# A change to a kernel

A Trainium2 kernel in Tile. Each change is traced through the code before it is run; then its result is given, and at the end why.

## The inputs

From the reference program:

~~~python
kernel_name = 'mk_conv_preact_d2_conv_nchw512_fcde54'
def setup_inputs(seed: int = 0):
    np.random.seed(seed)
    _w = jnp.asarray
    def _rec_inputs():
        import jax
        import jax.numpy as jnp
        _gk = jax.random.key(seed)
        x = -0.0002928 + 1 * jax.random.normal(jax.random.fold_in(_gk, 1), (8, 512, 32, 32), jnp.float32)
        return x
    x = _rec_inputs()
    def _L0_conv_setup():
        import jax, jax.numpy as jnp
        import numpy as np
        N_GROUPS = 32
        N_HEADS = 8
        GN_EPS = 1e-05
        key = jax.random.key(seed)
        k1, k2, k3 = jax.random.split(key, 3)
        B, C, H, W = (8, 512, 32, 32)
        x = jax.random.normal(k1, (B, C, H, W), dtype=jnp.float32)
        gn_w = jnp.ones((C,), dtype=jnp.float32)
        gn_b = jnp.zeros((C,), dtype=jnp.float32)
        qkv_w = jax.random.normal(k2, (3 * C, C), dtype=jnp.float32) * 0.02
        qkv_b = jnp.zeros((3 * C,), dtype=jnp.float32)
        proj_w = jax.random.normal(k3, (C, C), dtype=jnp.float32) * 0.02
        proj_b = jnp.zeros((C,), dtype=jnp.float32)
        return {'x': x, 'gn_w': gn_w, 'gn_b': gn_b, 'qkv_w': qkv_w, 'qkv_b': qkv_b, 'proj_w': proj_w, 'proj_b': proj_b}
    _L0_conv_all = _L0_conv_setup()
    _L0_conv_in = {k: v for k, v in _L0_conv_all.items() if k in ('gn_w', 'gn_b', 'qkv_w', 'qkv_b', 'proj_w', 'proj_b', )}
    del _L0_conv_all
    def _L1_conv_setup():
        import jax, jax.numpy as jnp
        import numpy as np
        B, C, H, W = (4, 512, 32, 32)
        HEADS = 8
        EPS = 1e-05
        key = jax.random.key(seed)
        ks = jax.random.split(key, 9)
        s = 1.0 / np.sqrt(C)
        return {'x': jax.random.normal(ks[0], (B, C, H, W), dtype=jnp.float32), 'w_q': jax.random.normal(ks[1], (C, C), dtype=jnp.float32) * s, 'w_k': jax.random.normal(ks[2], (C, C), dtype=jnp.float32) * s, 'w_v': jax.random.normal(ks[3], (C, C), dtype=jnp.float32) * s, 'w_head': jax.random.normal(ks[4], (HEADS, HEADS), dtype=jnp.float32) * (1.0 / np.sqrt(HEADS)), 'in_gamma': jnp.ones((HEADS,), dtype=jnp.float32) + 0.1 * jax.random.normal(ks[5], (HEADS,), dtype=jnp.float32), 'in_beta': 0.1 * jax.random.normal(ks[6], (HEADS,), dtype=jnp.float32), 'w_proj': jax.random.normal(ks[7], (C, C), dtype=jnp.float32) * s, 'b_proj': 0.02 * jax.random.normal(ks[8], (C,), dtype=jnp.float32)}
    _L1_conv_all = _L1_conv_setup()
    _L1_conv_in = {k: v for k, v in _L1_conv_all.items() if k in ('w_q', 'w_k', 'w_v', 'w_head', 'in_gamma', 'in_beta', 'w_proj', 'b_proj', )}
    del _L1_conv_all
    return {
        "x": x,
        "L0_conv_gn_w": _L0_conv_in["gn_w"],
        "L0_conv_gn_b": _L0_conv_in["gn_b"],
        "L0_conv_qkv_w": _L0_conv_in["qkv_w"],
        "L0_conv_qkv_b": _L0_conv_in["qkv_b"],
        "L0_conv_proj_w": _L0_conv_in["proj_w"],
        "L0_conv_proj_b": _L0_conv_in["proj_b"],
        "L1_conv_w_q": _L1_conv_in["w_q"],
        "L1_conv_w_k": _L1_conv_in["w_k"],
        "L1_conv_w_v": _L1_conv_in["w_v"],
        "L1_conv_w_head": _L1_conv_in["w_head"],
        "L1_conv_in_gamma": _L1_conv_in["in_gamma"],
        "L1_conv_in_beta": _L1_conv_in["in_beta"],
        "L1_conv_w_proj": _L1_conv_in["w_proj"],
        "L1_conv_b_proj": _L1_conv_in["b_proj"],
    }
~~~

## The kernel

This version passes the check below. Parts that the changes do not touch are left out, as marked.

~~~python
from contextlib import ExitStack
import concourse.bass as bass
import concourse.tile as tile
from concourse import mybir
from concourse.bass import ts
from concourse.masks import make_identity
from concourse._compat import with_exitstack
F32 = mybir.dt.float32
I32 = mybir.dt.int32
AF = mybir.ActivationFunctionType
ALU = mybir.AluOpType
AX = mybir.AxisListType
PSUM = bass.MemoryType.PSUM
DRAM = bass.MemoryType.DRAM
ENG = mybir.EngineType
P = 128
GN_CH = 16
EPS = 1e-5
Z_MAX, RZ_MAX = 1e17, 1e10
class Agenda:
    def __init__(self):
        self.work = {}
    def at(self, slot, fn):
        self.work.setdefault(slot, []).append(fn)
    def run(self, slot):
        for fn in self.work.pop(slot, []):
# ... lines 27 to 34 left out
):
    nc = tc.nc
    B, C, T = x_d.shape
# ... lines 38 to 41 left out
    D = C // H
    NCC = C // P
    NT = T // P
    FB = 512
    NFB = T // FB
    S0 = float(1.0 / (D ** 0.25))
    S1 = float(D ** -0.5)
    const = ctx.enter_context(tc.tile_pool(name="g_const", bufs=1))
# ... lines 50 to 54 left out
    stat = ctx.enter_context(tc.tile_pool(name="g_stat", bufs=2))
# ... lines 56 to 58 left out
    ps_a = ctx.enter_context(tc.tile_pool(name="g_ps_a", bufs=2, space=PSUM))
    def load_x(chunks):
        tiles = []
# ... lines 62 to 71 left out
    gnw = column("gnw", gn_w)
    gnb = column("gnb", gn_b)
    qkvb = column("qkvb", qkv_b)
# ... lines 75 to 86 left out
    for half in range(2):
        rows = slice(half * D, (half + 1) * D)
        nc.vector.tensor_copy(whs[rows], whv[rows, half])
# ... lines 90 to 95 left out
    w0 = weights("w0", qkv_wT)
# ... lines 97 to 103 left out
    ones = const.tile([P, P], F32, tag="ones", name="ones")
    nc.vector.memset(ones, 1.0)
    epst = const.tile([P, 1], F32, tag="epst", name="epst")
    nc.vector.memset(epst, EPS)
# ... lines 108 to 120 left out
    pbq = ps_a.tile([P, FB], F32, tag="acc", name="pbq")
    for oc in range(2 * NCC):
        for c in range(NCC):
            nc.tensor.matmul(
                pbq[:, oc : oc + 1], w0[:, c, ts(oc, P)], gnb[:, c : c + 1],
                start=(c == 0), stop=(c == NCC - 1),
            )
    nc.vector.tensor_add(bqk, pbq[:, : 2 * NCC], qkvb[:, : 2 * NCC])
    nc.vector.tensor_scalar_mul(bqk, bqk, S0)
    pbv = ps_a.tile([P, FB], F32, tag="acc", name="pbv")
    for c in range(NCC):
        gb = stat.tile([P, P], F32, tag="gb", name=f"gb_{c}")
        nc.vector.tensor_scalar_mul(gb, ones, gnb[:, c : c + 1])
        nc.tensor.matmul(
            pbv, gb, w0[:, c, 2 * C : 3 * C], start=(c == 0), stop=(c == NCC - 1)
        )
    nc.vector.tensor_add(bv, pbv, bv)
    def group_stats(x, nm):
# ... lines 139 to 144 left out
        means = stat.tile([P, NCC], F32, tag="means", name=f"means_{nm}")
        nc.vector.tensor_copy(means, mv[:, :, 0])
        pm = ps_a.tile([P, FB], F32, tag="acc", name=f"pm_{nm}")
        nc.tensor.matmul(pm[:, :NCC], gavg, means, start=True, stop=True)
        gm = stat.tile([P, NCC], F32, tag="gm", name=f"gm_{nm}")
        nc.vector.tensor_copy(gm, pm[:, :NCC])
        dm = stat.tile([P, NCC], F32, tag="dm", name=f"dm_{nm}")
        nc.vector.tensor_sub(dm, means, gm)
# ... lines 153 to 155 left out
        pv = ps_a.tile([P, FB], F32, tag="acc", name=f"pv_{nm}")
        nc.tensor.matmul(pv[:, :NCC], gavg, sq, start=True, stop=True)
        var = stat.tile([P, NCC], F32, tag="var", name=f"var_{nm}")
        nc.vector.tensor_copy(var, pv[:, :NCC])
        return gm, dm, var, inv_std(var, f"g_{nm}")
    def inv_std(var, nm):
        sd = stat.tile([P, var.shape[1]], F32, tag="sd", name=f"sd_{nm}")
        nc.scalar.activation(sd, var, AF.Sqrt, bias=epst)
        r = stat.tile([P, var.shape[1]], F32, tag="rstd", name=f"rstd_{nm}", bufs=4)
        nc.vector.reciprocal(r, sd)
        return r
    def normalize(dst, x, mean, scale):
        for c in range(NCC):
            nc.vector.tensor_scalar(
                dst[:, c], x[c], mean[:, c : c + 1], scale[:, c : c + 1],
                ALU.subtract, ALU.mult,
            )
    def project(w, o0, rhs, nm, evacuate):
        for oc in range(NCC):
            for f in range(NFB):
                ps = ps_a.tile([P, FB], F32, tag="acc", name=f"{nm}_{oc}_{f}")
# ... lines 177 to 183 left out
    def project_v(w, o0, n, v, nm, bias):
        for tk in range(NT):
            ps = ps_a.tile([P, FB], F32, tag="acc", name=f"{nm}_{tk}")
# ... lines 187 to 191 left out
            if bias is not None:
                nc.vector.tensor_add(v[:, tk], ps[:, :C], bias)
            elif tk % 2:
                nc.scalar.copy(v[:, tk], ps[:, :C])
            else:
                nc.vector.tensor_copy(v[:, tk], ps[:, :C])
    def attention(nm, groups, scores, weighted, squares=None):
        work = [(gi, h, i, j) for gi, (h, js) in enumerate(groups) for i, j in enumerate(js)]
        waiting = []
        aT = {}
        def back(gi, h, i, j, e):
# ... lines 203 to 205 left out
            for half in range(2):
# ... lines 207 to 210 left out
                dst = aT[gi][:, ts(half, n4), i]
                if half:
                    nc.scalar.copy(dst, pt)
                else:
                    nc.vector.tensor_copy(dst, pt)
            if i == len(js) - 1:
                weighted(gi, h, js, aT.pop(gi))
        for gi, h, i, j in work:
            ps = ps_s.tile([P, T], F32, tag="sc", name=f"sc_{nm}_{h}_{j}")
# ... lines 220 to 223 left out
            z = nmpool.tile([P, 1], F32, tag="z", name=f"z_{nm}_{h}_{j}")
            nc.scalar.activation(e, ps, AF.Exp, bias=mx, accum_out=z)
# ... lines 226 to 228 left out
            if squares is not None:
                nc.vector.tensor_mul(squares[:, H + h, j : j + 1], z, rz)
                junk = epool.tile([P, T], F32, tag="junk", name=f"junk_{nm}_{h}_{j}", bufs=1)
                nc.scalar.activation(
                    junk, e, AF.Square, accum_out=squares[:, h, j : j + 1]
# ... lines 234 to 239 left out
    gm, _, var, r1 = group_stats(x, f"0")
    v2 = stat.tile([P, NCC], F32, tag="v2", name=f"v2")
    nc.vector.tensor_mul(v2, var, r1)
    nc.vector.tensor_mul(v2, v2, r1)
    r2 = inv_std(v2, f"gg")
    sc = stat.tile([P, NCC], F32, tag="sc", name=f"scale")
    nc.vector.tensor_mul(sc, r1, r2)
    nc.vector.tensor_mul(sc, sc, gnw)
    n = act.tile([P, NCC, T], F32, tag="n", name=f"n0")
    normalize(n, x, gm, sc)
# ... lines 250 to 252 left out
    def evac_qk(dst, off):
        def go(oc, f, ps):
            bias = bqk[:, off + oc : off + oc + 1]
            if f % 2:
                nc.scalar.activation(dst[:, oc, ts(f, FB)], ps, AF.Identity, bias=bias, scale=S0)
            else:
                nc.vector.tensor_scalar(dst[:, oc, ts(f, FB)], ps, S0, bias, ALU.mult, ALU.add)
        return go
    project(w0, 0, n, f"pq0", evac_qk(q, 0))
    project(w0, C, n, f"pk0", evac_qk(k, NCC))
    project_v(w0, 2 * C, n, v, f"pv0", bv)
    normalize(n, x, gm, r1)
    def scores0(h, j, ps):
        r = slice((h % 2) * D, (h % 2) * D + D)
# ... lines 267 to 271 left out
    def weighted0(gi, h, js, aT):
        r = slice((h % 2) * D, (h % 2) * D + D)
        w = len(js) * P
        pa = ps_a.tile([P, FB], F32, tag="acc", name=f"pa0_{gi}")
        for c in range(NT):
            nc.tensor.matmul(
                pa[r, :w], v[:, c, ts(h, D)], aT[:, c].rearrange("p i q -> p (i q)"),
                start=(c == 0), stop=(c == NT - 1),
            )
        dst = n[r, h // 2, js[0] * P : js[0] * P + w]
        nc.vector.tensor_add(dst, pa[r, :w], dst)
# ... lines 283 to 286 left out
    def residual(bias):
        def go(oc, f, ps):
            dst = x[oc][:, ts(f, FB)]
            nc.vector.scalar_tensor_tensor(dst, ps, bias[:, oc : oc + 1], dst, ALU.add, ALU.add)
        return go
    project(wp0, 0, n, f"pp0", residual(pb0))
    gm, dm, _, r1 = group_stats(x, f"1")
    y = act.tile([P, NCC, T], F32, tag="n", name=f"y1")
    normalize(y, x, gm, r1)
# ... lines 296 to 299 left out
    def evac_q(oc, f, ps):
        src = ps.rearrange("p (i j) -> p j i", j=NT)
        dst = q[:, oc, :, ts(f, fi)]
        if f % 2:
            nc.scalar.copy(dst, src)
        else:
            nc.vector.tensor_copy(dst, src)
    def evac_k(oc, f, ps):
        if f % 2:
            nc.scalar.copy(k[:, oc, ts(f, FB)], ps)
# ... lines 310 to 315 left out
    nc.vector.tensor_mul(ys, dm, r1)
    nc.vector.tensor_scalar_mul(ys, ys, float(T))
    pvs = ps_a.tile([P, FB], F32, tag="acc", name=f"pvs")
    for h in range(H):
        for half in range(2):
            for c in range(NCC):
                nc.tensor.matmul(
                    pvs[half * D : half * D + D, h : h + 1],
                    wv[:, c, ts(h, D)], ys[:, c : c + 1],
# ... lines 325 to 329 left out
    squares = stat.tile([P, 2 * H, NT], F32, tag="squares", name=f"squares")
    pairs = [(0, 2), (1, 3), (4, 6), (5, 7)]
    qs = {}
    def scores1(g, j, ps):
        js = next(p for p in pairs if j in p)
        i = js.index(j)
        if i == 0:
            t = qspool.tile([P, NCC, 2, P], F32, tag="qs", name=f"qs_{g}_{j}")
            for c in range(NCC):
                nc.gpsimd.tensor_scalar(
                    t[:, c], q[:, c, js[0] : js[1] + 1 : 2], whs[:, g, c : c + 1], S1,
                    ALU.mult, ALU.mult,
# ... lines 342 to 349 left out
    def weighted1(gi, h, js, aT):
        r = slice((js[0] % 2) * D, (js[0] % 2) * D + D)
        pa = ps_a.tile([P, 2, P], F32, tag="acc", name=f"pa1_{gi}", padded_shape=[P, 4, P])
        for c in range(NT):
            nc.tensor.matmul(
                pa[r], v[:, c, ts(h, D)], aT[:, c],
# ... lines 356 to 358 left out
    attention(
        f"l1", [(g, p) for g in range(H) for p in pairs], scores1, weighted1, squares
    )
    red = stat.tile([P, 2 * H], F32, tag="red", name=f"red")
    nc.vector.reduce_sum(red, squares, axis=AX.X)
    pr = ps_a.tile([P, FB], F32, tag="acc", name=f"pr")
    nc.tensor.matmul(pr[:, : 2 * H], ones, red, start=True, stop=True)
# ... lines 366 to 368 left out
    var = stat.tile([P, H], F32, tag="ivar", name=f"ivar")
    nc.vector.tensor_mul(var, mean, mean)
    nc.vector.tensor_sub(var, mom[:, :H], var)
    a = inv_std(var, f"i")
# ... lines 373 to 377 left out
    for h in range(H):
        nc.vector.tensor_scalar(
            o[:, :, h], o[:, :, h], a[:, h : h + 1], cv[:, h : h + 1], ALU.mult, ALU.add
# ... lines 381 to 406 left out
):
    nc = tc.nc
    B, C, T = x_d.shape
    H = w_head.shape[0]
    D = C // H
    NCC = C // P
    NT = T // P
    FB = 512
    NFB = T // FB
    S0 = float(1.0 / (D ** 0.25))
    S1 = float(D ** -0.5)
    NR = 8
    Q8 = D // H
    const = ctx.enter_context(tc.tile_pool(name="const", bufs=1))
# ... lines 421 to 432 left out
    gnw = column("gnw", gn_w)
    gnb = column("gnb", gn_b)
    qkvb = column("qkvb", qkv_b)
# ... lines 436 to 443 left out
    ones = const_tile("ones", [P, P])
    nc.vector.memset(ones, 1.0)
# ... lines 446 to 462 left out
    with tc.tile_pool(name="ps_w", bufs=1, space=PSUM) as ps_w:
# ... lines 464 to 487 left out
    def rsqrt(pool, v, nm, w, steps=3):
        def t(s, dt=F32):
            return pool.tile([P, w], dt, tag=f"rs{s}_{w}", name=f"rs{s}_{nm}")
        sh = t("i", I32)
        nc.vector.tensor_scalar(sh, v.bitcast(I32), 1, None, ALU.arith_shift_right)
        g = t("g", I32)
        nc.vector.tensor_scalar(g, sh, -1.0, float(0x5F3759DF), ALU.mult, ALU.add)
        y = g.bitcast(F32)
        hv = t("h")
        nc.vector.tensor_scalar_mul(hv, v, -0.5)
        for s in range(steps):
            u = t("u")
            nc.vector.tensor_mul(u, y, y)
            nc.vector.tensor_mul(u, u, hv)
            yn = t(f"y{s}")
            nc.vector.scalar_tensor_tensor(yn, u, 1.5, y, ALU.add, ALU.mult)
            y = yn
        return y
    class GroupStats:
        def __init__(self, pool, psum, mv, nm, keep=3):
            self.keep = keep
            self.pool, self.psum, self.mv, self.nm = pool, psum, mv, nm
            self.w = mv.shape[1]
        def tile(self, tag, bufs=None):
            return self.pool.tile([P, self.w], F32, tag=tag, name=f"{tag}_{self.nm}", bufs=bufs)
        def means(self):
            self.m = self.tile("gs_m")
            nc.vector.tensor_copy(self.m, self.mv[:, :, 0])
            self.pm = self.psum(f"pm_{self.nm}")
            nc.tensor.matmul(self.pm[:, :self.w], gavg, self.m, start=True, stop=True)
        def squares(self):
            self.gm = self.tile("gs_gm", self.keep)
            nc.vector.tensor_copy(self.gm, self.pm[:, :self.w])
            self.dm = self.tile("gs_dm", self.keep)
            nc.vector.tensor_sub(self.dm, self.m, self.gm)
            sq = self.tile("gs_sq")
            nc.vector.tensor_mul(sq, self.dm, self.dm)
            nc.vector.tensor_add(sq, sq, self.mv[:, :, 1])
            self.pv = self.psum(f"pv_{self.nm}")
            nc.tensor.matmul(self.pv[:, :self.w], gavg, sq, start=True, stop=True)
        def root(self):
            self.var = self.tile("gs_var")
            nc.vector.tensor_copy(self.var, self.pv[:, :self.w])
            ve = self.tile("gs_ve")
            nc.vector.tensor_scalar_add(ve, self.var, EPS)
            y = rsqrt(self.pool, ve, self.nm, self.w)
            self.r1 = self.tile("gs_r1", self.keep)
            nc.vector.tensor_copy(self.r1, y)
    def channel_stats(pool, x, mv, nm):
        bn = pool.tile([P, NFB, 6], F32, tag="bn", name=f"bn_{nm}")
        for f in range(NFB):
            nc.vector.bn_stats(bn[:, f], x[:, ts(f, FB)])
        nc.vector.bn_aggr(mv, bn.rearrange("p f s -> p (f s)"))
    with ExitStack() as l0:
        xpool = l0.enter_context(tc.tile_pool(name="xpool", bufs=2))
        wpool = l0.enter_context(tc.tile_pool(name="wpool", bufs=1))
        act = l0.enter_context(tc.tile_pool(name="act", bufs=1))
        epool = l0.enter_context(tc.tile_pool(name="epool", bufs=7))
        zpool = l0.enter_context(tc.tile_pool(name="zpool", bufs=2))
        stat = l0.enter_context(tc.tile_pool(name="stat", bufs=2))
        ps_s = l0.enter_context(tc.tile_pool(name="ps_s", bufs=2, space=PSUM))
        ps_a = l0.enter_context(tc.tile_pool(name="ps_a", bufs=1, space=PSUM))
        def small_psum(nm):
            return ps_a.tile([P, FB], F32, tag="small", name=nm)
        def score_psum(nm):
            return ps_s.tile([P, 2, FB], F32, tag="s", name=nm)
        def load_x(b):
            tiles = []
            for c in range(NCC):
                t = xpool.tile([P, T], F32, tag=f"x{c}", name=f"x_{b}_{c}")
                nc.sync.dma_start(out=t, in_=x_d[b, ts(c, P), :])
                tiles.append(t)
            return tiles
        xs = {0: load_x(0)}
        def load_weights(t, src, o0, o1):
            for c in range(NCC):
                nc.scalar.dma_start(out=t[:, c, o0:o1], in_=src[ts(c, P), o0:o1])
        w0 = wpool.tile([P, NCC, 3 * C], F32, tag="w0", name="w0")
        wp0 = wpool.tile([P, NCC, C], F32, tag="wp0", name="wp0")
        for part in (1, 2, 0):
# ... lines 568 to 600 stand in the diff
                    channel_stats(stat, xs[b][c], mv[:, c], f"0_{b}_{c}")
            else:
                sums = stat.tile([P, 2, NCC], F32, tag="xsum", name=f"xsum_{b}")
                neg = stat.tile([P, NCC], F32, tag="xneg", name=f"xneg_{b}")
                def first(c):
                    junk = zpool.tile([P, T], F32, tag="junk", name=f"junk0_{b}_{c}", bufs=1)
                    nc.scalar.activation(
                        junk, xs[b][c], AF.Identity, accum_out=sums[:, 0, c : c + 1]
                    )
                def second(c):
                    junk = zpool.tile([P, T], F32, tag="junk", name=f"junk1_{b}_{c}", bufs=1)
                    nc.scalar.activation(
                        junk, xs[b][c], AF.Square, bias=neg[:, c : c + 1],
                        accum_out=sums[:, 1, c : c + 1],
                    )
                def moments(m):
                    nc.vector.tensor_scalar_mul(mv[:, :, m], sums[:, m], 1.0 / T)
                    if m == 0:
                        nc.vector.tensor_scalar_mul(neg, sums[:, 0], -1.0 / T)
                for c in range(NCC):
                    agenda.at(slot + 2 * c, lambda c=c: first(c))
                    agenda.at(slot + 10 + 2 * c, lambda c=c: second(c))
                agenda.at(slot + 8, lambda: moments(0))
                agenda.at(slot + 18, lambda: moments(1))
            agenda.at(slot + 20, gs.means)
            agenda.at(slot + 22, gs.squares)
            agenda.at(slot + 24, scale)
        def bias_xa(b):
            gs = st0[b]
# ... lines 630 to 659 stand in the diff
                if scale is None:
                    nc.scalar.copy(dst, ps)
                else:
                    nc.scalar.activation(dst, ps, AF.Identity, bias=bias, scale=scale)
            else:
                if scale is None:
                    nc.vector.tensor_copy(dst, ps)
                else:
                    nc.vector.tensor_scalar(dst, ps, scale, bias, ALU.mult, ALU.add)
        def channels(w, o0, rhs, nm, oc):
            ps = score_psum(f"{nm}_{oc}")
            for f in range(NFB):
                for c in range(NCC):
                    nc.tensor.matmul(
                        ps[:, f], w[:, c, o0 + oc * P : o0 + (oc + 1) * P],
                        rhs[:, c, ts(f, FB)],
                        start=(c == 0), stop=(c == NCC - 1),
                    )
            return ps
        def qk0(b, which, oc):
            tiles, o0 = (q_t, 0) if which == "q" else (k_t, NCC)
            if oc == 0:
                tiles[b] = act.tile([P, NCC, T], F32, tag=which, name=f"{which}0_{b}")
            ps = channels(w0, o0 * P, n_t[b], f"p{which}0_{b}", oc)
            evac(
                oc, tiles[b][:, oc], ps.rearrange("p f t -> p (f t)"), S0,
                bq[:, o0 // NCC, oc : oc + 1],
            )
        def v0(b, i):
            if i == 0:
                v_t[b] = act.tile([P, NT, C], F32, tag="v", name=f"v0_{b}")
            ps = score_psum(f"pv0_{b}_{i}")
            for m in range(2):
                for c in range(NCC):
                    nc.tensor.matmul(
                        ps[:, m], n_t[b][:, c, ts(2 * i + m, P)], w0[:, c, 2 * C :],
                        start=(c == 0), stop=(c == NCC - 1),
                    )
            evac(i, v_t[b][:, 2 * i : 2 * i + 2], ps)
        def out0(b, oc):
            ps = channels(wp0, 0, xa_t[b], f"pp0_{b}", oc)
            x = xs[b][oc]
            nc.vector.scalar_tensor_tensor(
                x, ps.rearrange("p f t -> p (f t)"), pb0[:, oc : oc + 1], x, ALU.add, ALU.add
            )
            nc.sync.dma_start(out=x1_d[b][ts(oc, P), :], in_=x)
            channel_stats(stat, x, mvs[:, b, oc], f"o0_{b}_{oc}")
        NG = NT
        NI = NFB * (H // 2) * NG
        def attention0(b, agenda):
            q, k, v = q_t[b], k_t[b], v_t[b]
            e, acc, u, zacc, zc, rzb = {}, {}, {}, {}, {}, {}
            def scores(i):
                f, hp, kc = i // (NG * H // 2), i // NG % (H // 2), i % NG
                ps = score_psum(f"s0_{b}_{i}")
                for c in range(2):
                    for m in range(2):
                        r = slice(m * D, m * D + D)
                        k0 = kc * P + c * D
                        nc.tensor.matmul(
                            ps[c * D : c * D + D, m], k[r, hp, k0 : k0 + D], q[r, hp, ts(f, FB)],
                            start=True, stop=True,
                        )
                e[i] = epool.tile([P, 2, FB], F32, tag="e", name=f"e0_{b}_{i}")
                nc.scalar.activation(e[i], ps, AF.Exp)
            def sums(i):
                g, kc = i // NG, i % NG
                if kc == 1:
                    zacc[g] = zpool.tile([P, 2, FB], F32, tag="zacc", name=f"zacc_{b}_{g}")
                    nc.vector.tensor_add(zacc[g], e[i - 1], e[i])
                elif kc > 1:
                    nc.vector.tensor_add(zacc[g], zacc[g], e[i])
            def values(i):
                g, hp, kc = i // NG, i // NG % (H // 2), i % NG
                if kc == 0:
                    acc[g] = [
                        ps_a.tile([P, FB], F32, tag=f"a{a}", name=f"a0_{b}_{g}_{a}", bufs=2 - a)
                        for a in range(2)
                    ]
                for a in range(2):
                    rows = slice(a * D, a * D + D)
                    for m in range(2):
                        nc.tensor.matmul(
                            acc[g][a][m * D : m * D + D], v[rows, kc, ts(2 * hp + m, D)],
# ... lines 744 to 768 stand in the diff
                nc.vector.reciprocal(rz, zs)
                zd = dram.tile([2, FB], F32, tag=f"zd0_{b}_{g}", name=f"zd0_{b}_{g}")
                nc.sync.dma_start(out=zd, in_=rz)
                rzb[g] = zpool.tile([P, FB], F32, tag="rzb", name=f"rzb_{b}_{g}")
                for m in range(2):
                    nc.sync.dma_start(
                        out=rzb[g][m * D : m * D + D], in_=zd[m].partition_broadcast(D)
                    )
                col = b * H + g
                junk = stat.tile([P, T // P], F32, tag="junk0", name=f"junkz_{b}_{g}")
                nc.vector.tensor_scalar(
                    junk, zs, 1.0, 0.0, ALU.mult, ALU.add, accum_out=chk[:, 1, col : col + 1]
                )
                r2 = stat.tile([P, T // P], F32, tag="r20", name=f"r2_{b}_{g}")
                nc.vector.scalar_tensor_tensor(
                    r2, rz, 1.0 / RZ_MAX, rz, ALU.mult, ALU.mult,
                    accum_out=chk[:, 0, col : col + 1],
# ... lines 786 to 794 stand in the diff
                    scores(i + 1)
                if i >= 2:
                    for w in (i - 2, i - 1):
                        values(w)
                        sums(w)
                    if (i - 1) % NG == NG - 1:
                        g = (i - 1) // NG
                        agenda.at(i + 2, lambda g=g: totals(g))
                        agenda.at(i + 6, lambda g=g: reciprocals(g))
# ... lines 804 to 836 stand in the diff
                for i in range(4):
                    qk0(b + 1, "k", i)
                    ag.run(slot)
                    slot += 1
                for i in range(4):
                    v0(b + 1, i)
            ag.flush()
            for oc in range(NCC):
                out0(b, oc)
            if b + 1 < B:
                for i in range(4):
                    qk0(b + 1, "q", i)
    with ExitStack() as l1:
        ypool = l1.enter_context(tc.tile_pool(name="ypool", bufs=1))
        qopool = l1.enter_context(tc.tile_pool(name="qopool", bufs=1))
        kvpool = l1.enter_context(tc.tile_pool(name="kvpool", bufs=1))
        rawpool = l1.enter_context(tc.tile_pool(name="rawpool", bufs=2))
        wtpool = l1.enter_context(tc.tile_pool(name="wtpool", bufs=1))
        repool = l1.enter_context(tc.tile_pool(name="repool", bufs=2 * NR))
        epool = l1.enter_context(tc.tile_pool(name="epool1", bufs=2))
        e2pool = l1.enter_context(tc.tile_pool(name="e2pool", bufs=3))
        zpool = l1.enter_context(tc.tile_pool(name="zpool1", bufs=1))
        stat = l1.enter_context(tc.tile_pool(name="stat1", bufs=2))
        gstat = l1.enter_context(tc.tile_pool(name="gstat", bufs=1))
        ps_a = l1.enter_context(tc.tile_pool(name="ps1_a", bufs=1, space=PSUM))
        ps_m = l1.enter_context(tc.tile_pool(name="ps1_m", bufs=3, space=PSUM))
        QB = T // NQB
        KB = 2 * P
        NKB = T // KB
        NX = 2 * NQB * NKB
        QLAG = NX // NQB
        R_ORDER = (0, 4, 1, 5, 2, 6, 3, 7)
        MLAG = 4
        def m_psum(nm):
            return ps_m.tile([P, 2, FB], F32, tag="m", name=nm)
        def small_psum1(nm):
            return m_psum(nm)[:, 0]
        y_t, qo_t, k_t, v_t, w_t = {}, {}, {}, {}, {}
        def load_w(key, src, chunks=range(NCC)):
            tag = {"v": "wtB", "p": "wp"}.get(key[0], "wtA")
            for c in chunks:
                if c == 0:
                    w_t[key] = wtpool.tile(
                        [P, NCC, C], F32, tag=tag, name=f"w{key[0]}_{key[1]}"
                    )
                nc.sync.dma_start(out=w_t[key][:, c], in_=src[ts(c, P)])
        def load_y(b, chunks=range(NCC)):
            for c in chunks:
                if c == 0:
                    y_t[b] = ypool.tile([P, NCC, T], F32, tag="y", name=f"y_{b}")
                nc.sync.dma_start(out=y_t[b][:, c], in_=x1_d[b][ts(c, P), :])
        gs = GroupStats(
            gstat, small_psum1, mvs.rearrange("p b c s -> p (b c) s"), "1", keep=1
        )
        gs.means()
        gs.squares()
        gs.root()
        gneg = const_tile("gneg", [P, B * NCC])
        nc.vector.scalar_tensor_tensor(gneg, gs.gm, -1.0, gs.r1, ALU.mult, ALU.mult)
        ys = gstat.tile([P, B, NCC], F32, tag="ys", name="ys")
        nc.vector.scalar_tensor_tensor(
            ys.rearrange("p b c -> p (b c)"), gs.dm, float(T), gs.r1, ALU.mult, ALU.mult
        )
        def normalize1(b, chunks=range(NCC)):
            for c in chunks:
                i = b * NCC + c
                y = y_t[b][:, c]
                if c % 2:
                    nc.scalar.activation(
                        y, y, AF.Identity, bias=gneg[:, i : i + 1], scale=gs.r1[:, i : i + 1]
                    )
                else:
                    nc.vector.tensor_scalar(
                        y, y, gs.gm[:, i : i + 1], gs.r1[:, i : i + 1],
                        ALU.subtract, ALU.mult,
# ... lines 912 to 927 left out
        def k_leave():
            for b, oc, ps in k_half.due:
                nc.scalar.copy(k_t[b][:, oc, :FB], ps[:, 0])
# ... lines 931 to 933 left out
        def v_pair(b, i):
# ... lines 935 to 944 left out
            nc.scalar.copy(v_t[b][:, 2 * i], ps[:, 0])
            nc.vector.tensor_copy(v_t[b][:, 2 * i + 1], ps[:, 1])
        vs = const_tile("vs", [P, H, B])
        def v_sums():
            ps = m_psum("pvs")
            w = w_t["v", 0]
            pv = ps[:, 0, : H * B].rearrange("p (g b) -> p g b", b=B)
            for g in range(H):
                for c in range(NCC):
                    for two in range(2):
                        nc.tensor.matmul(
                            pv[two * D : two * D + D, g], w[:, c, ts(g, D)], ys[:, :, c],
                            start=(c == 0), stop=(c == NCC - 1),
                        )
            nc.vector.tensor_copy(vs, pv)
        def q_chunk(b, oc):
# ... lines 961 to 970 left out
            for f in range(NFB):
                src = ps[:, f].rearrange("p (r i j) -> p j i r", r=NR, i=Q8)
                dst = qo_t[b][:, :, oc, ts(f, D)].rearrange("p j (i r) -> p j i r", r=NR)
                if f:
                    nc.scalar.copy(dst, src)
                else:
                    nc.vector.tensor_copy(dst, src)
# ... lines 978 to 985 left out
        def out1(b, oc):
# ... lines 987 to 998 left out
            nc.vector.scalar_tensor_tensor(
                x, ps.rearrange("p f t -> p (f t)"), pb1[:, oc : oc + 1], x, ALU.add, ALU.add
# ... lines 1001 to 1004 left out
        class Attention1:
# ... lines 1006 to 1008 left out
            def scores(self, x, i):
# ... lines 1010 to 1013 left out
                pv = ps.rearrange("p m (j k) -> p m j k", j=2)
                for j in range(2):
                    for c in range(2):
                        for m in range(2):
                            r = slice(m * D, m * D + D)
                            nc.tensor.matmul(
                                pv[c * D : c * D + D, m, j],
                                qo_t[b][r, 2 * qb + j, hp, ts(c, D)],
# ... lines 1022 to 1025 left out
                dst = self.raw[t][:, 2 * hp : 2 * hp + 2]
                if i == 0 and (x < MLAG or x % 2):
                    nc.vector.tensor_copy(dst, pv)
                else:
                    nc.scalar.copy(dst, pv)
# ... lines 1031 to 1037 left out
            def mix(self, y, j):
# ... lines 1039 to 1042 left out
                for r in R_ORDER:
                    for c in range(2):
                        k0 = kc * P + c * D
                        for a in range(2):
                            rows = slice(a * D, a * D + D)
                            nc.tensor.matmul(
                                ps[c * D : c * D + D, a, ts(r, D)],
                                self.re[t, r][rows, j, k0 : k0 + D],
                                wmix[rows].rearrange("p g i -> p (g i)"),
# ... lines 1052 to 1054 left out
            def squares(self, y, j):
                if y % QLAG == 0:
                    if j == 0:
                        self.z = zpool.tile([P, 2, T], F32, tag="z", name=f"z_{self.b}_{y}")
                        self.z2 = zpool.tile([P, 2, T], F32, tag="z2", name=f"z2_{self.b}_{y}")
# ... lines 1060 to 1074 left out
            def values(self, y):
                b, t, kc = self.b, y // 2, y % 2
                kc = t % NKB * 2 + kc
                if kc == 0:
                    self.acc = [
                        ps_a.tile([P, 2, QB], F32, tag=f"a{w}", name=f"a1_{b}_{y}_{w}")
# ... lines 1081 to 1083 left out
                for g in range(H):
                    w, s, two = g // 4, g // 2 % 2, g % 2
                    nc.tensor.matmul(
                        self.acc[w][two * D : two * D + D, s].rearrange(
                            "p (c i) -> p c i", i=Q8
                        ),
                        v_t[b][:, kc, ts(g, D)], e[:, g],
# ... lines 1091 to 1093 left out
            def leave(self, qb):
                for w in range(2):
                    for two in range(2):
                        for j in range(2):
                            src = self.acc[w][two * D : two * D + D, :, ts(j, P)]
                            dst = out_view(self.b)[j * D : j * D + D, qb].rearrange(
                                "p (a two t) -> p two a t", two=2, t=P
                            )[:, two, 2 * w : 2 * w + 2]
                            if w:
                                nc.vector.tensor_copy(dst, src)
                            else:
                                nc.scalar.copy(dst, src)
            def totals(self, qb):
                ps = m_psum(f"t_{self.b}_{qb}")
                row = e2pool.tile([P, 2, FB], F32, tag="e2", name=f"row_{self.b}_{qb}")
                for m, z in ((1, self.z2), (0, self.z)):
                    for c in range(4):
                        nc.tensor.matmul(
# ... lines 1112 to 1114 left out
                            ones[:, :32],
# ... lines 1116 to 1118 left out
                nc.vector.tensor_copy(row[:, 1], ps[:, 1])
                nc.scalar.copy(row[:, 0], ps[:, 0])
                self.rows = []
                for m in range(2):
                    c = stat.tile([P, 16], F32, tag=f"c{m}", name=f"c{m}_{self.b}_{qb}")
                    nc.sync.dma_start(out=c, in_=row[0::32, m])
                    self.rows.append(c)
            def reciprocals(self, qb):
                b = self.b
                zc, z2c = self.rows
# ... lines 1129 to 1132 left out
                self.rzb = zpool.tile([P, T], F32, tag="rzb", name=f"rzb_{b}_{qb}")
                for two in range(2):
                    nc.sync.dma_start(
                        out=self.rzb[two * D : two * D + D], in_=zd[two].partition_broadcast(D)
# ... lines 1137 to 1139 left out
                nc.vector.tensor_scalar(
                    junk, zc, 1.0, 0.0, ALU.mult, ALU.add, accum_out=chk[:, 1, col : col + 1]
                )
                r2 = stat.tile([P, 16], F32, tag="r2", name=f"r2_{b}_{qb}")
                nc.vector.scalar_tensor_tensor(
                    r2, rz, 1.0 / RZ_MAX, rz, ALU.mult, ALU.mult,
# ... lines 1146 to 1149 left out
                nc.vector.scalar_tensor_tensor(
                    r2, r2, RZ_MAX, z2c, ALU.mult, ALU.mult, accum_out=self.s2[:, qb : qb + 1]
                )
            def divide(self, qb):
                dst = out_view(self.b)[:, qb]
                nc.vector.tensor_mul(dst, dst, self.rzb)
            def instance(self):
                b = self.b
                s = stat.tile([P, 1], F32, tag="is", name=f"is_{b}")
# ... lines 1159 to 1162 left out
            def instance_end(self):
                b = self.b
                ps = small_psum1(f"pi_{b}")
                nc.tensor.matmul(ps[:, :H], ones, self.sb, start=True, stop=True)
                var = stat.tile([P, H], F32, tag="ivar", name=f"ivar_{b}")
                nc.vector.tensor_scalar(
                    var, ps[:, :H], 1.0 / (T * T), EPS - 1.0 / (T * T), ALU.mult, ALU.add
                )
                r = rsqrt(stat, var, f"i_{b}", H)
# ... lines 1172 to 1174 left out
                nc.vector.scalar_tensor_tensor(
                    self.cv, self.A, -1.0 / T, bet8, ALU.mult, ALU.add
                )
                nc.vector.tensor_mul(self.cv, self.cv, vs[:, :, b])
            def affine(self, g):
                o = out_view(self.b)[:, :, ts(g, P)]
                A, cv = self.A[:, g : g + 1], self.cv[:, g : g + 1]
                if g % 2:
                    nc.scalar.activation(o, o, AF.Identity, bias=cv, scale=A)
                else:
                    nc.vector.tensor_scalar(o, o, A, cv, ALU.mult, ALU.add)
            def half_step(self, x, ag):
# ... lines 1187 to 1191 left out
                if 0 <= w < NX:
                    self.squares(w, 0)
# ... lines 1194 to 1196 left out
                if 0 <= w < NX:
                    self.squares(w, 1)
# ... lines 1199 to 1211 left out
                if 0 <= w < NX:
                    self.values(w)
                    self.e.pop(w)
                    if w % QLAG == QLAG - 1:
                        qb = w // QLAG
                        self.totals(qb)
                        if qb < NQB - 1:
                            ag.at(x + 2, lambda: self.reciprocals(qb))
                            ag.at(x + 5, lambda: self.divide(qb))
                ag.run(x)
# ... lines 1222 to 1233 left out
        for oc in range(NCC):
            q_chunk(0, oc)
        NV = NT // 4
        for b in range(B):
            more = b + 1 < B
            a = Attention1(b)
            ag = Agenda()
            for i in range(NV):
                ag.at(1, lambda i=i: v_pair(b, NV + i))
            if more:
                for c in range(NCC):
                    ag.at(6 + 2 * c, lambda c=c: load_y(b + 1, [c]))
                    ag.at(14 + 2 * c, lambda c=c: load_w(("k", b + 1), wkT, [c]))
                    ag.at(22 + 2 * c, lambda c=c: load_w(("v", b + 1), wvT, [c]))
                    ag.at(24 + c, lambda c=c: normalize1(b + 1, [c]))
                for i in range(2 * NCC):
                    ag.at(NX + i // 2, lambda i=i: k_half(b + 1, i))
            for x in range(NX + MLAG + 1):
                a.half_step(x, ag)
# ... lines 1253 to 1255 left out
            ag.flush()
# ... lines 1257 to 1278 left out
        nc.tensor.matmul(pf[:, 0:1], ones, good, start=True, stop=True)
# ... lines 1280 to 1331 left out
~~~

## The check

Each version is built for the chip and then run in the instruction-level simulator with its race detector on. The run must end, and the outputs must be finite and agree with the reference within bounds. A version can fail by a data race, a semaphore race, a deadlock, NaN or inf, wrong values, a read of memory that it has not written, or a refusal by the build. The simulator fills memory that was never written with NaN and refuses most reads of bytes that still belong to an earlier tile. Tile gives a tile its slot at its first write; tiles of one tag take their slots in the order in which the code first writes them, while other ready work may be reordered; a deadlock over slots is found when the kernel is built. The race detector takes semaphore waits and drains, with what follows from them, as order. Queue order serves between TensorE's matmuls and transposes, except in the row-tile case below; on another engine it does not order a compute instruction's write after an earlier compute instruction's read, whatever the distance. It also counts as data races, when nothing orders them, two engines on one PSUM bank and 32-partition quadrant, reads included; two matmuls from different row tiles of one tiling mode into one bank and quadrant; and two Pool instructions in which different Q7 cores both read or both write the same 16 partitions, the cores being counted from each operand's start partition. A wait on an engine's compute instruction covers its earlier compute instructions. Most reads of SBUF or PSUM bytes last written under another tensor's name are refused, padding included.

## Change 1, to the kernel above

~~~diff
--- before.py
+++ after.py
@@ -568,33 +568,28 @@
             load_weights(w0, qkv_wT, part * C, part * C + C)
         load_weights(wp0, proj_wT, 0, C)
         bq = wpool.tile([P, 3, NCC], F32, tag="bq", name="bq")
-        def bias0(part):
-            pbq = small_psum(f"pbq_{part}")
-            for oc in range(NCC):
-                for c in range(NCC):
-                    nc.tensor.matmul(
-                        pbq[:, oc : oc + 1], w0[:, c, ts(part * NCC + oc, P)], gnb[:, c : c + 1],
-                        start=(c == 0), stop=(c == NCC - 1),
-                    )
-            dst = bq[:, part]
-            nc.vector.tensor_add(dst, pbq[:, :NCC], qkvb[:, part * NCC : part * NCC + NCC])
-            if part < 2:
-                nc.vector.tensor_scalar_mul(dst, dst, S0)
+        nc.vector.tensor_copy(bq.rearrange("p i c -> p (i c)"), qkvb)
+        nc.vector.tensor_scalar_mul(bq[:, :2], bq[:, :2], S0)
         st0 = {}
         n_t, xa_t, q_t, k_t, v_t = {}, {}, {}, {}, {}
         def stats0(b, agenda, slot):
             mv = stat.tile([P, NCC, 2], F32, tag="mv", name=f"mv_{b}")
             gs = GroupStats(stat, small_psum, mv, f"0_{b}")
             def scale():
-                gs.root()
-                v2 = stat.tile([P, NCC], F32, tag="v2", name=f"v2_{b}")
-                nc.vector.tensor_mul(v2, gs.var, gs.r1)
-                nc.vector.tensor_mul(v2, v2, gs.r1)
-                nc.vector.tensor_scalar_add(v2, v2, EPS)
-                r2 = rsqrt(stat, v2, f"gg_{b}", NCC)
+                var = stat.tile([P, NCC], F32, tag="gvar", name=f"gvar_{b}")
+                nc.vector.tensor_copy(var, gs.pv[:, :NCC])
+                ve = stat.tile([P, 2, NCC], F32, tag="gve", name=f"gve_{b}")
+                nc.vector.tensor_scalar_add(ve[:, 0], var, EPS)
+                nc.vector.tensor_scalar(
+                    ve[:, 1], var, 1.0 + EPS, EPS * EPS, ALU.mult, ALU.add
+                )
+                y = rsqrt(stat, ve.rearrange("p i c -> p (i c)"), f"g_{b}", 2 * NCC)
+                gs.r1 = y[:, :NCC]
                 gs.sc = stat.tile([P, NCC], F32, tag="sc", name=f"scale_{b}")
-                nc.vector.tensor_mul(gs.sc, gs.r1, r2)
-                nc.vector.tensor_mul(gs.sc, gs.sc, gnw)
+                nc.vector.tensor_mul(gs.sc, y[:, NCC:], gnw)
+                gs.nn = stat.tile([P, NCC], F32, tag="nn", name=f"nn_{b}")
+                nc.vector.tensor_mul(gs.nn, gs.gm, gs.sc)
+                nc.vector.tensor_sub(gs.nn, gnb, gs.nn)
                 st0[b] = gs
             if b == 0:
                 for c in range(NCC):
@@ -630,30 +625,22 @@
             gs.nb = stat.tile([P, NCC], F32, tag="nb", name=f"nb_{b}")
             nc.vector.tensor_mul(gs.nb, gs.gm, gs.r1)
             nc.vector.tensor_sub(gs.nb, bq[:, 2], gs.nb)
-        def normalize0(b, c, eng):
+        def normalize0(b, c):
             if c == 0:
                 n_t[b] = act.tile([P, NCC, T], F32, tag="n", name=f"n_{b}")
             gs = st0[b]
-            if eng is None:
-                neg = stat.tile([P, 1], F32, tag="nneg", name=f"nneg_{b}_{c}")
-                nc.vector.scalar_tensor_tensor(
-                    neg, gs.gm[:, c : c + 1], -1.0, gs.sc[:, c : c + 1], ALU.mult, ALU.mult
-                )
-                nc.scalar.activation(
-                    n_t[b][:, c], xs[b][c], AF.Identity, bias=neg, scale=gs.sc[:, c : c + 1]
-                )
-                return
-            eng.tensor_scalar(
-                n_t[b][:, c], xs[b][c], gs.gm[:, c : c + 1], gs.sc[:, c : c + 1],
-                ALU.subtract, ALU.mult,
-            )
+            dst, sc, nn = n_t[b][:, c], gs.sc[:, c : c + 1], gs.nn[:, c : c + 1]
+            if b == 0 and c % 2 == 0:
+                nc.vector.tensor_scalar(dst, xs[b][c], sc, nn, ALU.mult, ALU.add)
+            else:
+                nc.scalar.activation(dst, xs[b][c], AF.Identity, bias=nn, scale=sc)
         def start_xa(b, c):
             if c == 0:
                 xa_t[b] = act.tile([P, NCC, T], F32, tag="xa", name=f"xa_{b}")
             gs = st0[b]
-            nc.gpsimd.tensor_scalar(
-                xa_t[b][:, c], xs[b][c], gs.r1[:, c : c + 1], gs.nb[:, c : c + 1],
-                ALU.mult, ALU.add,
+            nc.scalar.activation(
+                xa_t[b][:, c], xs[b][c], AF.Identity,
+                bias=gs.nb[:, c : c + 1], scale=gs.r1[:, c : c + 1],
             )
         def evac(i, dst, ps, scale=None, bias=None):
             if i % 2:
@@ -744,25 +731,32 @@
                             e[i][rows, m], start=(kc == 0), stop=(kc == NG - 1),
                         )
                 if kc == NG - 1:
-                    u[g] = zpool.tile([P, FB], F32, tag="u", name=f"u_{b}_{g}", bufs=3)
-                    nc.scalar.copy(u[g], acc[g][1])
+                    u[g] = [
+                        zpool.tile([P, FB], F32, tag=f"u{a}", name=f"u_{b}_{g}_{a}")
+                        for a in range(2)
+                    ]
+                    for a in (1, 0):
+                        nc.scalar.copy(u[g][a], acc[g][a])
             def totals(g):
-                z = score_psum(f"z_{b}_{g}")
+                z = [
+                    ps_a.tile([P, FB], F32, tag="a0", name=f"z_{b}_{g}", bufs=2),
+                    small_psum(f"z_{b}_{g}_1"),
+                ]
                 for a in range(2):
                     rows = slice(a * D, a * D + D)
                     for m in range(2):
                         nc.tensor.matmul(
-                            z[m * D : m * D + D, a], ones[rows, :D], zacc[g][rows, m],
+                            z[a][m * D : m * D + D], ones[rows, :D], zacc[g][rows, m],
                             start=True, stop=True,
                         )
                 row = zpool.tile([P, 2, FB], F32, tag="row", name=f"row0_{b}_{g}", bufs=1)
-                nc.scalar.copy(row[:, 0], z[:, 0])
-                nc.vector.tensor_copy(row[:, 1], z[:, 1])
+                nc.scalar.copy(row[:, 0], z[0])
+                nc.vector.tensor_copy(row[:, 1], z[1])
                 zc[g] = stat.tile([P, 2, T // P], F32, tag="zc", name=f"zc_{b}_{g}")
                 for a in range(2):
                     nc.sync.dma_start(out=zc[g][:, a], in_=row[0::D, a])
             def reciprocals(g):
-                nc.vector.tensor_add(u[g], acc[g][0], u[g])
+                nc.vector.tensor_add(u[g][0], u[g][0], u[g][1])
                 zs = stat.tile([P, T // P], F32, tag="zs", name=f"zs_{b}_{g}")
                 nc.vector.tensor_add(zs, zc[g][:, 0], zc[g][:, 1])
                 rz = stat.tile([P, T // P], F32, tag="rz0", name=f"rz_{b}_{g}")
@@ -786,9 +780,9 @@
                 )
             def finish(g):
                 hp, f = g % (H // 2), g // (H // 2)
-                nc.vector.tensor_mul(u[g], u[g], rzb[g])
+                nc.vector.tensor_mul(u[g][0], u[g][0], rzb[g])
                 dst = xa_t[b][:, hp, ts(f, FB)]
-                nc.vector.tensor_add(dst, dst, u[g])
+                nc.vector.tensor_add(dst, dst, u[g][0])
             for i in range(0, NI + 2, 2):
                 if i < NI:
                     scores(i)
@@ -804,33 +798,27 @@
                         agenda.at(i + 10, lambda g=g: finish(g))
                 agenda.run(i)
                 agenda.run(i + 1)
-        bias0(1)
         first = Agenda()
         stats0(0, first, 0)
         first.flush()
         for c in range(NCC):
-            if c % 2:
-                normalize0(0, c, None)
-            else:
-                normalize0(0, c, nc.vector)
+            normalize0(0, c)
         for i in range(4):
             qk0(0, "k", i)
-        bias0(2)
         for i in range(4):
             v0(0, i)
-        bias0(0)
         for i in range(4):
             qk0(0, "q", i)
         for b in range(B):
             ag = Agenda()
             ag.at(1, lambda: bias_xa(b))
             for c in range(NCC):
-                ag.at(2 + c, lambda c=c: start_xa(b, c))
+                ag.at(2 + 2 * c, lambda c=c: start_xa(b, c))
             if b + 1 < B:
                 ag.at(4, lambda: xs.__setitem__(b + 1, load_x(b + 1)))
                 stats0(b + 1, ag, 12)
                 for c in range(NCC):
-                    ag.at(40 + 4 * c, lambda c=c: normalize0(b + 1, c, nc.gpsimd))
+                    ag.at(40 + 4 * c, lambda c=c: normalize0(b + 1, c))
             attention0(b, ag)
             slot = NI + 2
             if b + 1 < B:
~~~

### Trace

1. Hunks in order.
   - `bias0` goes. `bq` [P,3,4] becomes a copy of `qkvb`, with its first two parts scaled by `S0`.
   - `scale()` drops `gs.root()`. New `stat` tags are `gvar`, `gve` and `nn`, and the `rs*` tags become width 8. `gs.r1` is now a slice of the `rsqrt` result.
   - `normalize0` uses `sc` and `nn` on Vector or Scalar. `start_xa` moves from GpSimd to Scalar.
   - `u[g]` becomes two SBUF tiles, tags `u0` and `u1`, two buffers each.
   - `z` moves from `ps_s` to tag `a0` (2 banks) and tag `small` (1 bank).
   - `reciprocals` and `finish` follow. The `start_xa` slots become 2, 4, 6, 8, and the `bias0` calls go.

2. Bias algebra. Before, n = (x − gm)·sc, and W·gnb + qkvb was added afterwards. Now `nn` = gnb − gm·sc and n = x·sc + nn, so W·n carries W·gnb. Q and K get ps·S0 + `bq`, with `bq[:, :2]` already scaled. For V, the weights of a softmax sum to 1, so W_v·gnb passes through the average, and `bias_xa` adds only `bq[:, 2]` = qkvb. Part indices 0 and 1 come from `bq[:, o0 // NCC, oc : oc + 1]` with o0 = 0 and 4. The values agree.

3. Is the fused second norm right? Before, r1 = (v+e)^-½ and r2 = (v·r1² + e)^-½. The product r1·r2 is (v + e(v+e))^-½ = (v(1+e) + e²)^-½. That is `ve[:, 1]`, from `1.0 + EPS, EPS * EPS`. Both halves of `ve` are written before `rsqrt` reads all 8 columns. Result columns 0..3 give r1 and 4..7 the product, which is then multiplied by `gnw`. The merged view is contiguous, so `bitcast` sees 8 plain 4-byte words. Three Newton steps are kept.

4. Lifetime of `gs.r1`. It lives in tag `rsy2_8`, two buffers, one tile per batch. Batch b+1 is written at slot 36 of attention b. Batch b is read last by `start_xa` at slot 8 of attention b, and b+2 comes in attention b+1 at slot 36. Two buffers are enough. `gs.gm` has three through `keep`. `sc` and `nn` are written at slot 36 and read at 40, 44, 48, 52. The `rsu_8` tile is dead after each step.

5. Operands of the moved work. `normalize0` on Vector takes two fp32 [P,1] scalars from SBUF. The Scalar form is func(scale·in + bias) with fp32 [P,1] pointers, which ACTIVATE accepts. `start_xa` computes x·r1 + nb, as before. `bias_xa` runs at slot 1 before slot 2, and the first `finish` on `xa` is at slot 18, after slot 8. No Pool instruction is added, and Tile derives the waits from tile accesses. The tile `n` for b+1 is first written at slot 40, after the Q, K and V projections of b have read the old one.

6. Run `attention0`: NG = 8, NI = 64. At i = 8, `values(7)` closes group 0 and queues totals(0) at 10, reciprocals(0) at 14 and finish(0) at 18. In general these are 8g+10, 8g+14 and 8g+18; the last totals(7) is at 66, run from the slots after the loop or by the flush.

7. Tag `a0`. acc[0] is first written at i = 2 and copied out at i = 8. At i = 10, `values(8)` writes acc[1] into the other bank, then totals(0) writes z into acc[0]'s old bank, freed by `nc.scalar.copy(u[g][a], acc[g][a])`. At i = 18, acc[2] needs a bank: acc[1] was copied at 16 and z(0) was copied to `row`. A middle trip, g = 4, has z at 42, acc[5] opened at 42 and acc[6] at 50, the same pattern. Nothing is held for a later allocation of the tag. `a1` has one bank: acc[g][1] is copied at the group's end before the next group's write.

8. Tag `small`, one bank. Its new users come at 10, 18, 26, 34, 42, ..., and the stats of b+1 use it at 32 (`pm`), 34 (`pv`) and 36 (read of `pv`). Slot 34 holds, in insertion order, gs.squares, finish(2), totals(3). So the code writes `pv`, then z(3)[1], and only at slot 36 reads `gs.pv`. Does z(3)[1] deadlock or overwrite `pv`? Its first write waits for the release of `pv`, which depends on all accessors, the slot 36 copy among them.

9. Follow that copy: `nc.vector.tensor_copy(var, gs.pv[:, :NCC])`. It needs the `pv` matmul and a `gvar` buffer, of which there are two. It does not need z(3), `row`, `zc` or any score tile. The `pv` matmul in turn needs `pm` released, and its reader is the `gs_gm` copy in the same `squares`. z(2)[1] from slot 26 leaves through `nc.vector.tensor_copy(row[:, 1], z[1])`. So there is no cycle: the copy is ready work and can be placed ahead of the stalled matmul and of the Vector copy of z(3). The first-write order pm, pv, z is kept. This costs time only.

10. PSUM rules. Banks: `ps_s` 2×2 = 4, `a0` 2, `a1` 1, `small` 1, total 8, unchanged. In `totals`, row tile 0 (`rows` 0..63) writes only `z[0]` and row tile 1 only `z[1]`, in different banks. Within one bank, m = 0 and 1 write partitions 0..63 and 64..127, separate quadrants. Each matmul is 512 fp32 columns, one bank, with start and stop set. Scalar reads `z[0]` and Vector reads `z[1]`, different banks. The two `acc` copies are both on Scalar. All 128 partitions of both z tiles are written before being copied.

11. `u` tiles. u[g] is written at 8g+8 and read last at 8g+18. u[g+1] comes at 8g+16 and u[g+2] at 8g+24, so two buffers hold. `reciprocals` adds the two key halves in place into `u[g][0]`, and `finish` multiplies and adds that one: the same sum as before.

12. SBUF in bytes per partition. `xpool` 32768, `w0` 24576, `wp0` 8192, `bq` 64, `act` 81920, `epool` 28672. `zpool` = zacc 8192 + junk 4096 + u 8192 + row 4096 + rzb 4096 = 28672. The sum is 204864 of about 212992, leaving 8128 for `const` and `stat`. The net growth in `zpool` is 2048. `stat` is some 26 tags of 32 to 64 bytes, near 2 KiB. The constants in the printed code include `ones`, `chk`, `mvs` and columns, each at most 768 bytes. Part of `const` is left out, so this total is not formed exactly; nothing printed exceeds the room.

13. Removed waits. `bias0` consumed `w0` and `small` early, and no later line reads those results. `bq` now waits only on the DMA of `qkvb`. `gs.var` and the old `gs_r1` are unused in this layer; layer 1 still calls `gs.root()` itself.

14. Weighing. The algebra holds, every new name is written before it is read, and banks and row tiles are separate. The riskiest new access is z(3)[1] in `small` between the write and the read of `pv`; `nc.vector.tensor_copy(var, gs.pv[:, :NCC])`, which needs nothing from `totals`, closes it. The residual risk is the unseen constants' space. The forecast is a pass.

Verdict before the run: it passes the check (chance of passing: 86 in 100).

### Result

The version deadlocked.

~~~text
DeadlockException: Deadlock detected!
Tile z_0_3_1_949 (needed by I-952, InstMatmult from kernel.py::748) is waiting for a slot of tag 'small' of pool 'ps_a' (bufs=1); all of that tag's slots are held by pv_0_1_944.
If the tiles on a line above must be live at the same time, raise bufs= for their tag or give some of them another tag.
  line 1316, in kernel: with _tile.TileContext(nc) as tc:
~~~

## Trying a fix

The message says that z_0_3_1 (batch 0, group 3, second half), first written by matmul I-952, waits for the one `small` slot, held by pv_0_1. `stats0(b + 1, ag, 12)` puts means, squares and scale at slots 32, 34 and 36; totals(3) is also at 34, behind squares. So z is first written in code before the `gvar` copy, the only reader of `pv`. Steps 8 and 9 saw this order but relied on that copy being moved ahead of the stalled matmul and its `row` copy; the build did not find such a way. The change set this off with `small_psum(f"z_{b}_{g}_1")`. The repair can place both reads of `small` before the next totals. Base 10 gives 30, 32 and 34, with scale ahead of totals(3); no bank is free for more buffers.

~~~diff
--- before.py
+++ after.py
@@ -817,5 +817,5 @@
             if b + 1 < B:
                 ag.at(4, lambda: xs.__setitem__(b + 1, load_x(b + 1)))
-                stats0(b + 1, ag, 12)
+                stats0(b + 1, ag, 10)
                 for c in range(NCC):
                     ag.at(40 + 4 * c, lambda c=c: normalize0(b + 1, c))
~~~

Totals fall at 26 and 34. `pm` is written at 30 and read at 32, `pv` is written at 32 and read at 34 by scale, which was queued before totals(3). Each `small` tile is therefore read before the next one is written. The moments move to 18 and 28, still after their sums; x is loaded at 4, and normalization stays at 40 onward. No space is added. The remaining risk is a fault that the build stop hid, such as constants' space or a race. Chance of passing: 87 in 100.

The patched version passed the check.

The run confirms that with base 10 the build finds an order and the check passes; the patched version was not run on a chip. The patch cures the fault for the check, adds no wait or buffer and keeps the whole change. It moves the batch's sums two slots earlier as well, and relies on `scale` being queued ahead of `totals(3)` at slot 34. The last three `agenda.at` offsets in `stats0` were another place to mend.

## Why change 1 failed

The deciding rule is that with bufs=1 a tag's next tile cannot be written until the holder's last use is done. It comes from the rule that tiles of one tag are first written in code order, and from the message. The message does not name what kept the holder's reader back; that it was the order on Vector, where the copy into `row[:, 1]` stands earlier, is only likely.

Before the change, z came from `score_psum`, in another pool, so `totals` could fall between `squares` and `scale` without asking for `small`.

On a chip. The build stops while the instructions are being ordered, so no program exists and nothing reaches a chip.

The trace in hindsight. Step 8 found the exact place. Step 9 closed it wrongly with "the copy is ready work and can be placed ahead of the stalled matmul and of the Vector copy of z(3)", and its "This costs time only" is false with it. That the copy has no data dependence on z(3) is right. That the scheduler would therefore lift a later reader over a request stalled for its slot was assumed. The allowance that other ready work may be reordered does not promise it.

The agenda arithmetic with bufs=1 already showed a second tile of the tag requested inside the life of the first, which is a deadlock if Vector keeps its code order, with the copy into `row[:, 1]` ahead of the `gvar` copy. Step 14 repeats the false closure.

Step 12 puts the `stat` tags at 32 to 64 bytes, but `zc` alone is 2 buffers × 2 × 8 × 4 = 128 bytes. This does not change the result.

To carry over. When a change gives a bufs=1 tag a new user, list that tag's first writes and last reads in code order, agenda slots and the order within a slot included. If another first write falls before the holder's last read, do not count on reordering to free the slot.
